# A change to a kernel

A Trainium2 kernel in raw Bass for eight cores. Each change is traced through the code before it is run; then its result is given, and at the end why.

## The inputs

From the reference program:

~~~python
kernel_name = 'mk_seq_preln_d1_jaxref_1024_cc2df4'
def setup_inputs(seed: int = 0):
    np.random.seed(seed)
    _w = jnp.asarray
    def _L0_attn_setup():
        import jax, jax.numpy as jnp
        import numpy as np
        N_EMBD = 1024
        N_HEAD = 16
        HEAD_SIZE = 64
        LN_EPS = 0.001
        key = jax.random.key(seed)
        ks = jax.random.split(key, 7)
        B, S, D, H, E = (4, 2048, N_EMBD, N_HEAD, HEAD_SIZE)
        x = jax.random.normal(ks[0], (B, S, D), dtype=jnp.float32)
        scale = 1.0 / np.sqrt(D)
        Wq = jax.random.normal(ks[1], (H, D, E), dtype=jnp.float32) * scale
        Wk = jax.random.normal(ks[2], (H, D, E), dtype=jnp.float32) * scale
        Wv = jax.random.normal(ks[3], (H, D, E), dtype=jnp.float32) * scale
        Wo = jax.random.normal(ks[4], (H * E, D), dtype=jnp.float32) * scale
        gamma = jnp.ones((D,), dtype=jnp.float32)
        beta = jnp.zeros((D,), dtype=jnp.float32)
        return {'x': x, 'Wq': Wq, 'Wk': Wk, 'Wv': Wv, 'Wo': Wo, 'gamma': gamma, 'beta': beta}
    _L0_attn_in = _L0_attn_setup()
    def _L0_ffn_setup():
        import jax, jax.numpy as jnp
        import numpy as np
        DIM = 1024
        HIDDEN = 3072
        SCALE = 1.0 / 127.0
        def _dequant(w_int, dtype):
            return w_int.astype(dtype) * jnp.asarray(SCALE, dtype)
        key = jax.random.key(seed)
        k_x, k_g, k_u, k_d = jax.random.split(key, 4)
        x = jax.random.normal(k_x, (4, 2048, DIM), dtype=jnp.float32)
        w_gate = jax.random.randint(k_g, (HIDDEN, DIM), -127, 128, dtype=jnp.int32)
        w_up = jax.random.randint(k_u, (HIDDEN, DIM), -127, 128, dtype=jnp.int32)
        w_down = jax.random.randint(k_d, (DIM, HIDDEN), -127, 128, dtype=jnp.int32)
        return {'x': x, 'w_gate': w_gate, 'w_up': w_up, 'w_down': w_down}
    _L0_ffn_in = _L0_ffn_setup()
    _d = {
        "L0_attn_x": _L0_attn_in["x"],
        "L0_attn_Wq": _L0_attn_in["Wq"],
        "L0_attn_Wk": _L0_attn_in["Wk"],
        "L0_attn_Wv": _L0_attn_in["Wv"],
        "L0_attn_Wo": _L0_attn_in["Wo"],
        "L0_attn_gamma": _L0_attn_in["gamma"],
        "L0_attn_beta": _L0_attn_in["beta"],
        "L0_ffn_w_gate": _L0_ffn_in["w_gate"],
        "L0_ffn_w_up": _L0_ffn_in["w_up"],
        "L0_ffn_w_down": _L0_ffn_in["w_down"],
    }
    _x0 = _d["L0_attn_x"]
    _d["L0_attn_x"] = jax.random.normal(jax.random.fold_in(jax.random.key(seed), 1), (16, 2048, 1024), dtype=_x0.dtype)
    del _x0
    return _d
~~~

## The kernel

This version passes the check below.

~~~python
import numpy as np
import concourse.bass as bass
import concourse.mybir as mybir
from concourse.alu_op_type import AluOpType
from concourse.bass_utils import run_bass_kernel_spmd
from collections import namedtuple
from contextlib import ExitStack
F32 = mybir.dt.float32
BF16 = mybir.dt.bfloat16
I32 = mybir.dt.int32
ACT = mybir.ActivationFunctionType
AX = mybir.AxisListType
ALU = AluOpType
NCORE = 8
B_TOT = 16
SEQ = 2048
D = 1024
NHC = 24
NCH = 8
LN_EPS_PRE = 1e-5
LN_EPS_3 = 1e-3
QRING = 8
ARING = 16
NPB = 4
FILL = [(x[:-1], int(x[-1])) for x in """q4 q5 q6 q7 k4 nq1 b0 b1 k5 b2 b3 k6 b4 b5 k7 b6 b7 v4 nk1 w0 w1
v5 v6 s1 v7 t0 t1 t2 t3 w2 w3 q0 q1 q2 q3 w4 w5 k0 nq0 k1 k2 k3 w6 w7 v0 nk0 v1 v2 s0 v3""".split()]
TICKS = {"q": 8, "k": 8, "v": 8, "w": 8, "b": 1, "nq": 1, "nk": 1, "t": 4, "s": 1}
LN1_STAT = {("w", 3): (2, 0), ("k", 1): (2, 1), ("q", 5): (1, 2), ("b", 7): (1, 3)}
LN1_R = {("q", 0): (2, 0), ("k", 2): (2, 1), ("q", 6): (1, 2), ("v", 4): (1, 3)}
LN1_Z = {("q", 1): (2, 0), ("k", 3): (2, 1), ("q", 7): (1, 2), ("nk", 1): (1, 3)}
LN3_A = {("v", 5): 0, ("q", 0): 1, ("k", 0): 2, ("w", 7): 3}
LN3_R = {("v", 5): 0, ("q", 1): 1, ("nq", 0): 2, ("w", 7): 3}
LN3_X = {("v", 7): 0, ("q", 2): 1, ("k", 1): 2, ("v", 0): 3}
LN2_S0 = {("t", 0): 0, ("q", 3): 1, ("k", 2): 2, ("v", 1): 3}
LN2_S1 = {("t", 1): 0, ("w", 4): 1, ("k", 3): 2, ("v", 2): 3}
LN2_R = {("t", 2): 0, ("w", 5): 1, ("w", 6): 2, ("s", 0): 3}
LN2_Z = {("t", 3): 0, ("k", 0): 1, ("w", 7): 2, ("v", 3): 3}
SEMS = """d_cf d_gb d_cb d_ce d_xin d_xr0 d_xr1 d_xr2 d_x1s0 d_x1s1 d_x1s2 d_z2s d_wo d_zi0 d_zi1
d_wd0 d_wd1 d_wd2 d_xf0 d_xf1 d_xf2 d_o0 d_o1 d_o2 ex sc av mk anc sln inv fmm fed fea sq bnd st1
rln r1 zd st3 r3 xb vs vx st2 r2 z2d tmm tev gmm umm silu hm dmm oadd""".split()
Sems = namedtuple("Sems", SEMS)
class Tally(dict):
    def __call__(self, name, k=1):
        self[name] = self.get(name, 0) + k
        return self[name]
    def now(self, name):
        return self.get(name, 0)
def ntiles(g):
    return 4 * (g % 4) + 4
def width(g, tau):
    j = tau - 4 * (g % 4)
    return (512, 0) if j <= 0 else (512 - 128 * j, 128 * j)
def first_step(g):
    return sum(8 * ntiles(c) for c in range(g))
NSTEP = first_step(NCH)
NDUO = NSTEP // 2
TILE_OF = [(g, pr, tau) for g in range(NCH) for pr in range(8) for tau in range(ntiles(g))]
def chunk_of(g, kind, i):
    if kind in ("b", "w"):
        return g - 1
    if kind == "t":
        return g + 1
    if kind in ("q", "k", "v"):
        return g if i >= 4 else g + 1
    return g if i == 1 else g + 1
def here(g, kind, i):
    return 0 <= chunk_of(g, kind, i) < NCH
def normed(g):
    return 1 <= g <= NCH
def portions(g):
    items = [(k, i, TICKS[k]) for k, i in FILL]
    if g < 0 or g >= NCH:
        return [[(k, i, 0, n) for k, i, n in items]]
    steps = [width(g, tau)[0] + 100 for _ in range(8) for tau in range(ntiles(g))]
    total, every = sum(n for _, _, n in items), sum(steps)
    out, done, at, pos, before = [], 0, 0, 0, 0
    for m in range(0, len(steps), 2):
        done += steps[m] + steps[m + 1]
        goal = -(-total * done // every)
        duo = []
        while at < len(items) and goal > before + pos:
            k, i, n = items[at]
            take = min(n - pos, goal - before - pos)
            duo.append((k, i, pos, pos + take))
            pos += take
            if pos == n:
                at, pos, before = at + 1, 0, before + n
        out.append(duo)
    return out
PORTIONS = {g: portions(g) for g in range(-1, NCH + 1)}
def ended(g, m):
    return [(kind, i) for kind, i, lo, hi in PORTIONS[g][m] if hi == TICKS[kind]]
def on_act(g, kind):
    return kind in ("q", "k", "v") and (g < 0 or g % 4 < 2 or (g % 4 == 2 and kind == "v"))
GROUPS = [(g, k, i) for g in range(-1, NCH + 1) for k, i in FILL if here(g, k, i)]
GROUP_NO = {key: f + 1 for f, key in enumerate(GROUPS)}
EMPTIED = [(0, 0)]
for _g, _k, _i in GROUPS:
    _d, _a = EMPTIED[-1]
    EMPTIED.append((_d, _a + 1) if on_act(_g, _k) else (_d + 1, _a))
def kent(seq, c, p):
    if seq == 0:
        return c * 8 + p
    return ((0, 1, 8, 9, 16, 17, 24, 25), (2, 3, 4, 5, 6, 7, 10, 11),
            (12, 13, 14, 15, 18, 19, 20, 21), (22, 23, 26, 27, 28, 29, 30, 31))[c][p]
def vent(seq, t, half):
    if seq == 0:
        return half * 16 + t
    if half == 0:
        return t if t < 4 else t + 4
    return 4 + t if t < 4 else 16 + t
def seq_of(c, kind, i):
    return 16 * c + 8 * (i // 4) + (4 if kind == "k" else 0) + i % 4
def norm_no(c, kind, i):
    return 4 * c + 2 * i + (1 if kind == "nk" else 0)
NORMS = sorted(((norm_no(chunk_of(g, k, i), k, i), (g, k, i)) for g, k, i in GROUPS if k in ("nq", "nk")))
def build_program():
    nc = bass.Bass("TRN2", target_bir_lowering=False, dynamic_dma_scratch_size=8192)
    dx = nc.dram_tensor("x", [2 * SEQ, D], F32, kind="ExternalInput")
    dwq = nc.dram_tensor("wq", [8, 128, D], F32, kind="ExternalInput")
    dwk = nc.dram_tensor("wk", [8, 128, D], F32, kind="ExternalInput")
    dwv = nc.dram_tensor("wv", [8, 128, D], F32, kind="ExternalInput")
    dwo = nc.dram_tensor("wo", [8, 128, D], F32, kind="ExternalInput")
    dwg = nc.dram_tensor("wg", [NHC, 128, D], I32, kind="ExternalInput")
    dwu = nc.dram_tensor("wu", [NHC, 128, D], I32, kind="ExternalInput")
    dwd = nc.dram_tensor("wd", [NHC, 128, D], I32, kind="ExternalInput")
    dgb = nc.dram_tensor("gb", [128, 2 * D], F32, kind="ExternalInput")
    dcb = nc.dram_tensor("cb", [128, 1384], F32, kind="ExternalInput")
    dcf = nc.dram_tensor("cf", [128, 138], F32, kind="ExternalInput")
    dx1 = nc.dram_tensor("x1", [2 * SEQ, D], F32, kind="Internal")
    dz2 = nc.dram_tensor("z2", [2 * SEQ, D], BF16, kind="Internal")
    dout = nc.dram_tensor("o", [2 * SEQ, D], F32, kind="ExternalOutput")
    base = 8320
    def at(name, shape, dtype, offset):
        return nc.alloc_sbuf_tensor_at(name, shape, dtype, offset=base + offset)
    wq = at("wq_s", [128, 8, 8, 128], BF16, 0)
    wk = at("wk_s", [128, 8, 8, 128], BF16, 16384)
    wv = at("wv_s", [128, 2, 8, 512], BF16, 32768)
    wo = at("wo_s", [128, 8, D], BF16, 49152)
    kb = at("kb", [128, 32, 512], BF16, 65536)
    vb = at("vb", [128, 32, 512], BF16, 98304)
    zt = at("zt", [128, 8, 512], BF16, 131072)
    qb = at("qb", [128, QRING, 512], BF16, 139264)
    an = at("an", [128, ARING, 512], BF16, 147456)
    gam = at("gam", [128, D], F32, 163840)
    bet = at("bet", [128, D], F32, 167936)
    xin = at("xin", [128, D], F32, 172032)
    zb = at("zb", [128, 4, D], BF16, 176128)
    xr = [at("xr%d" % i, [128, D], F32, 184320 + 4096 * i) for i in range(3)]
    yb = at("yb", [128, D], F32, 196608)
    z2b = at("z2b", [128, D], BF16, 200704)
    pb = [at("pb%d" % i, [128, 2, 512], BF16, 202752 + 2048 * i) for i in range(NPB)]
    inv = at("inv", [128, 512], BF16, 210944)
    sqb = at("sqb", [128, 4, 512], BF16, 211968)
    cb = at("cb_s", [128, 1384], BF16, 217088)
    cf = at("cf_s", [128, 138], F32, 219872)
    small = at("small", [128, 118], F32, 220448)
    spots = ([2048 * i for i in (0, 1, 2, 3, 8, 9, 10, 11, 16, 17, 18, 19)]
             + [2048 * i for i in (4, 5, 6, 7, 12, 13, 14, 15, 20, 21, 22, 23)] + [131072 + 2048 * i for i in range(4)]
             + [65536 + 1024 * e for e in (0, 8, 2, 4, 12, 14, 22, 26)]
             + [98304 + 1024 * e for e in (0, 2, 8, 10, 12, 14, 16, 18)]
             + [65536 + 1024 * e for e in (16, 24, 6, 10, 18, 20, 28, 30)]
             + [98304 + 1024 * e for e in (4, 6, 20, 22, 24, 26, 28, 30)]
             + [139264 + 2048 * i for i in range(4)] + [49152 + 2048 * i for i in range(8)])
    fw = [at("fw%d" % i, [128, D], BF16, spots[i]) for i in range(72)]
    wg, wu, wd = fw[0:48:2], fw[1:48:2], fw[48:72]
    hb = at("hb", [128, NHC, 512], BF16, 147456)
    z2t = [at("z2t%d" % i, [128, 8, 512], BF16, 172032 + 8192 * i) for i in range(2)]
    xf = [at("xf%d" % i, [128, D], F32, 188416 + 4096 * i) for i in range(3)]
    sg = [at("sg%d" % i, [128, 512], F32, 200704 + 2048 * i) for i in range(2)]
    zi = [at("zi%d" % i, [128, D], BF16, 204800 + 2048 * i) for i in range(2)]
    mask = cb[:, 0:128]
    ident = cb[:, 128:256]
    heads32 = cb[:, 256:288]
    head_a = cf[:, 134:138]
    head_b = cf[:, 0:4]
    neg16 = cf[:, 4:132]
    eps1 = cf[:, 132:133]
    eps3 = cf[:, 133:134]
    lnt = [[small[:, 2 * k + i:2 * k + i + 1] for i in range(2)] for k in range(3)]
    r3s = [small[:, 6 + i:7 + i] for i in range(2)]
    r2s = [small[:, 8 + i:9 + i] for i in range(2)]
    mv3 = [small[:, 10 + 2 * i:12 + 2 * i] for i in range(2)]
    mv2 = [small[:, 14 + 2 * i:16 + 2 * i] for i in range(2)]
    mv1 = [small[:, 18 + 2 * i:20 + 2 * i] for i in range(4)]
    qm = small[:, 26:28]
    km = small[:, 28:30]
    kn = small[:, 30:32]
    b2 = small[:, 32:34]
    bias = [small[:, 34 + 8 * i:42 + 8 * i] for i in range(2)]
    bexp = small[:, 50:66]
    r1s = [small[:, 66 + i:67 + i] for i in range(16)]
    bns = [small[:, 82 + 12 * k:94 + 12 * k] for k in range(3)]
    def onesw(pr):
        return cb[:, 295 - pr:359 - pr]
    def esel(pr):
        return cb[:, 360 + 128 * pr:488 + 128 * pr]
    def qent(g, p):
        return (8 * g + p) % QRING
    def aent(g, p):
        return (8 * g + p) % ARING
    def xbuf(c, i):
        return (xin, xr[0], xr[1], xr[2])[i] if c == 0 else xin
    def rows(dram, c, i):
        t = 4 * c + i
        return dram[128 * t:128 * t + 128, :]
    with ExitStack() as stack:
        ent = stack.enter_context
        s01 = ent(nc.psum_tensor("s01", [128, 2, 512], F32))
        s23 = ent(nc.psum_tensor("s23", [128, 2, 512], F32))
        p4 = ent(nc.psum_tensor("p4", [128, 512], F32))
        p5 = ent(nc.psum_tensor("p5", [128, 512], F32))
        p6 = ent(nc.psum_tensor("p6", [128, 512], F32))
        p7 = ent(nc.psum_tensor("p7", [128, 512], F32))
        spair = [s01, s23]
        fbank = [p6, p7]
        gbank = [s01[:, 0, :], s01[:, 1, :]]
        ubank = [s23[:, 0, :], s23[:, 1, :]]
        dbank = [p4, p5]
        S = Sems(*[ent(nc.semaphore(name)) for name in SEMS])
        d_w = [ent(nc.semaphore("d_w%d" % i)) for i in range(24)]
        d_x0 = [ent(nc.semaphore("d_x0_%d" % i)) for i in range(4)]
        d_xr = [S.d_xr0, S.d_xr1, S.d_xr2]
        d_x1s = [S.d_x1s0, S.d_x1s1, S.d_x1s2]
        d_zi = [S.d_zi0, S.d_zi1]
        d_wd = [S.d_wd0, S.d_wd1, S.d_wd2]
        d_xf = [S.d_xf0, S.d_xf1, S.d_xf2]
        d_o = [S.d_o0, S.d_o1, S.d_o2]
        with nc.Block() as blk0:
            every = list(S) + d_w + d_x0
            @blk0.vector
            def _(v0):
                for sem in every[0::4]:
                    v0.sem_clear(sem)
            @blk0.scalar
            def _(a0):
                for sem in every[1::4]:
                    a0.sem_clear(sem)
            @blk0.sync
            def _(y0):
                for sem in every[2::4]:
                    y0.sem_clear(sem)
            @blk0.gpsimd
            def _(g0):
                for sem in every[3::4]:
                    g0.sem_clear(sem)
        block = ent(nc.Block())
        @block.tensor
        def _(pe):
            n = Tally()
            pe.wait_ge(S.d_cf, 16)
            pe.wait_ge(S.d_cb, 16)
            def emptied(f):
                if on_act(*GROUPS[f - 1][:2]):
                    pe.wait_ge(S.fea, EMPTIED[f][1])
                else:
                    pe.wait_ge(S.fed, EMPTIED[f][0])
            def all_emptied(f):
                pe.wait_ge(S.fed, EMPTIED[f][0])
                if EMPTIED[f][1]:
                    pe.wait_ge(S.fea, EMPTIED[f][1])
            def project(w_of, rhs_of, lo, hi, bank):
                for dc in range(lo, hi):
                    for h in range(2):
                        r = slice(64 * h, 64 * h + 64)
                        last = pe.matmul(bank[r, :], w_of(dc)[:, r], rhs_of(dc), start=(dc == 0),
                                         stop=(dc == 7), tile_position=(0, 64 * h),
                                         skip_group_check=True)
                if hi == 8:
                    last.then_inc(S.fmm, 1)
            def fill(g, kind, i, lo, hi):
                if not here(g, kind, i):
                    return
                f = GROUP_NO[g, kind, i]
                if lo == 0 and f > 2:
                    emptied(f - 2)
                bank = fbank[f % 2]
                if kind in ("q", "k"):
                    w = wq if kind == "q" else wk
                    if lo == 0 and g <= 0 and chunk_of(g, kind, i) == 0:
                        pe.wait_ge(d_w[i + (8 if kind == "k" else 0)], 16)
                    if lo == 0 and (kind, i) == ("q", 0):
                        all_emptied(GROUP_NO[g, "t", 3])
                    project(lambda dc: w[:, i, dc, :], lambda dc: zt[:, dc, :], lo, hi, bank)
                elif kind == "v":
                    half, t = divmod(i, 4)
                    if lo == 0 and g <= 0 and chunk_of(g, kind, i) == 0:
                        for j in range(4):
                            pe.wait_ge(d_w[16 + 4 * half + j], 16)
                    project(lambda dc: zt[:, dc, 128 * t:128 * t + 128],
                            lambda dc: wv[:, half, dc, :], lo, hi, bank)
                elif kind == "w":
                    t, half = divmod(i, 2)
                    if lo == 0 and i == 0:
                        all_emptied(GROUP_NO[g, "b", 7])
                        if g == 1:
                            pe.wait_ge(S.d_wo, 128)
                    project(lambda p: an[:, aent(g - 1, p), 128 * t:128 * t + 128],
                            lambda p: wo[:, p, 512 * half:512 * half + 512], lo, hi, bank)
                elif kind == "b":
                    if i == 0:
                        pe.wait_ge(S.inv, g)
                        if g == 1:
                            pe.wait_ge(S.d_ce, 16)
                    for h in range(2):
                        r = slice(64 * h, 64 * h + 64)
                        last = pe.matmul(bank[r, :], esel(i)[:, r], inv[:], start=True, stop=True,
                                         tile_position=(0, 64 * h), skip_group_check=True)
                    last.then_inc(S.fmm, 1)
                elif kind in ("nq", "nk"):
                    pe.wait_ge(S.sq, 4 * norm_no(chunk_of(g, kind, i), kind, i) + 4)
                    for j in range(4):
                        last = pe.matmul(bank[32 * j:32 * j + 32, :], heads32, sqb[:, j, :], start=True,
                                         stop=True, tile_position=(0, 32 * j), skip_group_check=True)
                    last.then_inc(S.fmm, 1)
                elif kind == "s":
                    pe.wait_ge(S.vs, n("vs", 4 if chunk_of(g, kind, i) % 4 else 3))
                    pe.matmul(bank[:, 0:8], neg16, bexp[:, 8 * i:8 * i + 8], start=True,
                              stop=True).then_inc(S.fmm, 1)
                elif kind == "t":
                    if lo == 0:
                        pe.wait_ge(S.zd, 4 * (g + 1) + i + 1)
                    tb = bank[:].bitcast(BF16)
                    for dc in range(2 * lo, 2 * hi):
                        last = pe.transpose(tb[:, 128 * dc:128 * dc + 128],
                                            zb[:, i, 128 * dc:128 * dc + 128], ident)
                    if hi == 4:
                        last.then_inc(S.fmm, 1)
            def scores(step):
                g, pr, tau = TILE_OF[step]
                w, off = width(g, tau)
                if step == first_step(g):
                    all_emptied(GROUP_NO[g - 1, "v", 3])
                elif (pr, tau) == (4, 0):
                    all_emptied(GROUP_NO[g, "v", 7])
                if step >= 2:
                    pe.wait_ge(S.ex, step - 1)
                ke, qe, c = kent(g // 4, tau // 4, pr), qent(g, pr), 128 * (tau % 4)
                for h in range(2):
                    r = slice(64 * h, 64 * h + 64)
                    last = pe.matmul(spair[step % 2][:, h, 0:w], kb[r, ke, c:c + 128],
                                     qb[r, qe, off:off + w], start=True, stop=True,
                                     tile_position=(64 * h, 0), skip_group_check=True)
                last.then_inc(S.sc, 1)
            def values(t):
                g, pr, tau = TILE_OF[t]
                w, off = width(g, tau)
                pe.wait_ge(S.ex, t + 1)
                if tau >= 4 * (g % 4):
                    pe.wait_ge(S.mk, n("mk"))
                if tau == 0:
                    if t > 0:
                        pe.wait_ge(S.anc, 8 * g + pr)
                    if pr == 0 and g > 0:
                        pe.wait_ge(S.inv, g)
                end = tau == ntiles(g) - 1
                ve = vent(g // 4, tau, pr // 4)
                for h in range(2):
                    r = slice(64 * h, 64 * h + 64)
                    hc = 128 * (pr % 4) + 64 * h
                    pe.matmul(p4[r, off:off + w], vb[:, ve, hc:hc + 64], pb[t % NPB][:, h, 0:w],
                              start=(tau == 0), stop=end, tile_position=(0, 64 * h),
                              skip_group_check=True)
                for h in range(2):
                    r = slice(64 * h, 64 * h + 64)
                    last = pe.matmul(p5[r, off:off + w], onesw(pr), pb[t % NPB][:, h, 0:w],
                                     start=(pr == 0 and tau == 0), stop=(pr == 7 and end),
                                     tile_position=(0, 64 * h), skip_group_check=True)
                last.then_inc(S.av, 1)
            for kind, i, lo, hi in PORTIONS[-1][0]:
                fill(-1, kind, i, lo, hi)
            for g in range(NCH):
                for m, portion in enumerate(PORTIONS[g]):
                    step = first_step(g) + 2 * m
                    scores(step)
                    scores(step + 1)
                    for kind, i, lo, hi in portion:
                        fill(g, kind, i, lo, hi)
                    if step >= 2:
                        values(step - 2)
                        values(step - 1)
            for t in range(NSTEP - 2, NSTEP):
                values(t)
            for kind, i, lo, hi in PORTIONS[NCH][0]:
                fill(NCH, kind, i, lo, hi)
            def turn(c, i):
                pe.wait_ge(d_zi[i % 2], n("zi%d" % (i % 2), 16))
                if n("turn") > 2:
                    pe.wait_ge(S.tev, n.now("turn") - 2)
                elif n.now("turn") == 1:
                    all_emptied(len(GROUPS))
                tb = fbank[i % 2][:].bitcast(BF16)
                for dc in range(8):
                    last = pe.transpose(tb[:, 128 * dc:128 * dc + 128],
                                        zi[i % 2][:, 128 * dc:128 * dc + 128], ident)
                last.then_inc(S.tmm, 1)
            for i in range(4):
                turn(0, i)
            for c in range(NCH):
                pe.wait_ge(S.tev, 4 * (c + 1))
                for hc in range(NHC):
                    if c == 0:
                        pe.wait_ge(d_w[hc], 48)
                    if n("gate") > 2:
                        pe.wait_ge(S.silu, n.now("gate") - 2)
                    for dc in range(8):
                        last = pe.matmul(gbank[hc % 2], wg[hc][:, 128 * dc:128 * dc + 128],
                                         z2t[c % 2][:, dc, :], start=(dc == 0), stop=(dc == 7))
                    last.then_inc(S.gmm, 1)
                    if n.now("gate") > 2:
                        pe.wait_ge(S.hm, n.now("gate") - 2)
                    for dc in range(8):
                        last = pe.matmul(ubank[hc % 2], wu[hc][:, 128 * dc:128 * dc + 128],
                                         z2t[c % 2][:, dc, :], start=(dc == 0), stop=(dc == 7))
                    last.then_inc(S.umm, 1)
                for j in range(8):
                    t, half = divmod(j, 2)
                    if n("down") > 2:
                        pe.wait_ge(S.oadd, n.now("down") - 2)
                    for hc in range(NHC):
                        if j == 0:
                            pe.wait_ge(S.hm, NHC * c + hc + 1)
                            if c == 0 and hc % 8 == 0:
                                pe.wait_ge(d_wd[hc // 8], 128)
                        last = pe.matmul(dbank[j % 2][:], hb[:, hc, 128 * t:128 * t + 128],
                                         wd[hc][:, 512 * half:512 * half + 512], start=(hc == 0),
                                         stop=(hc == NHC - 1))
                    last.then_inc(S.dmm, 1)
                    if half == 1 and c + 1 < NCH:
                        turn(c + 1, t)
        @block.vector
        def _(v):
            n = Tally()
            v.wait_ge(S.d_cf, 16)
            def norm_stats(src, parts, half):
                st = v.bn_stats(parts[:, 6 * half:6 * half + 6], src[:, 512 * half:512 * half + 512])
                if half == 1:
                    st.then_inc(S.bnd, 1)
                    n("bnd")
            def norm_sums(parts, mv, done):
                v.wait_ge(S.bnd, n.now("bnd"))
                v.bn_aggr(mv, parts).then_inc(done, 1)
            def stats1(c, i):
                t = 4 * c + i
                if c == 0:
                    v.wait_ge(d_x0[i], 16)
                else:
                    v.wait_ge(S.d_xin, 16 * (t - 3))
                if t > 0:
                    v.wait_ge(S.st1, t)
                for half in range(2):
                    norm_stats(xbuf(c, i), bns[0], half)
                norm_sums(bns[0], mv1[t % 4], S.st1)
            def z_of(c, i):
                t = 4 * c + i
                v.wait_ge(S.r1, t + 1)
                if c > 0:
                    v.wait_ge(S.fmm, GROUP_NO[c - 2, "t", i])
                v.tensor_scalar(zb[:, i, :], xbuf(c, i)[:], mv1[t % 4][:, 0:1], r1s[t % 16],
                                ALU.subtract, ALU.mult).then_inc(S.zd, 1)
            def evac(g, kind, i):
                f = GROUP_NO[g, kind, i]
                c = chunk_of(g, kind, i)
                bank = fbank[f % 2]
                v.wait_ge(S.fmm, f)
                if kind == "q":
                    v.tensor_copy(qb[:, qent(c, i), :], bank[:]).then_inc(S.fed, 1)
                elif kind == "k":
                    v.tensor_copy(kb[:, kent(c // 4, c % 4, i), :], bank[:]).then_inc(S.fed, 1)
                elif kind == "v":
                    half, t = divmod(i, 4)
                    v.tensor_copy(vb[:, vent(c // 4, 4 * (c % 4) + t, half), :],
                                  bank[:]).then_inc(S.fed, 1)
                elif kind == "t":
                    v.tensor_copy(zt[:, :, 128 * i:128 * i + 128],
                                  bank[:].bitcast(BF16).rearrange("p (d t) -> p d t", d=8)
                                  ).then_inc(S.fed, 1)
                elif kind == "b":
                    a = an[:, aent(g - 1, i), :]
                    if i == 0:
                        v.wait_ge(S.anc, 8 * g)
                    v.tensor_tensor(a, a, bank[:], ALU.mult).then_inc(S.fed, 1)
                elif kind == "w":
                    half = i % 2
                    t = 4 * (g - 1) + i // 2
                    cols = slice(512 * half, 512 * half + 512)
                    if half == 0:
                        v.wait_ge(d_xr[t % 3], 16 * (t // 3 + 1))
                        if t > 0:
                            v.wait_ge(S.vx, 2 * t)
                            v.wait_ge(S.st3, t)
                    v.scalar_tensor_tensor(yb[:, cols], xr[t % 3][:, cols], r1s[t % 16], bank[:],
                                           ALU.mult, ALU.add).then_inc(S.fed, 1)
                    v.wait_ge(S.fed, EMPTIED[f][0])
                    norm_stats(yb, bns[1], half)
                    if half == 1:
                        norm_sums(bns[1], mv3[t % 2], S.st3)
                elif kind == "nq":
                    v.tensor_reduce(qm[:, i:i + 1], bank[:], AX.X, ALU.max).then_inc(S.fed, 1)
                elif kind == "nk":
                    j = slice(i, i + 1)
                    kk = kn if c % 4 else km
                    v.tensor_reduce(kk[:, j], bank[:], AX.X, ALU.max).then_inc(S.fed, 1)
                    v.wait_ge(S.fed, EMPTIED[f][0])
                    if c % 4:
                        v.tensor_tensor(km[:, j], km[:, j], kn[:, j], ALU.max).then_inc(S.vs, 1)
                        v.wait_ge(S.vs, n("vs"))
                    v.tensor_tensor(b2[:, j], qm[:, j], km[:, j], ALU.add).then_inc(S.vs, 1)
                    v.wait_ge(S.vs, n("vs"))
                    for h, head in enumerate((head_a, head_b)):
                        v.tensor_scalar(bexp[:, 8 * i + 4 * h:8 * i + 4 * h + 4], head, b2[:, j], None,
                                        ALU.mult).then_inc(S.vs, 1)
                    n("vs", 2)
                elif kind == "s":
                    v.tensor_reduce(bias[c % 2][:, 4 * i:4 * i + 4],
                                    bank[:, 0:8].rearrange("p (h c) -> p c h", h=2),
                                    AX.X, ALU.min).then_inc(S.fed, 1)
            def after(g, kind, i):
                key = (kind, i)
                if here(g, kind, i) and not on_act(g, kind):
                    evac(g, kind, i)
                if normed(g):
                    if key in LN3_A:
                        t = 4 * (g - 1) + LN3_A[key]
                        if t == 0:
                            v.wait_ge(S.d_gb, 32)
                        v.wait_ge(S.st3, t + 1)
                        v.scalar_tensor_tensor(yb[:], yb[:], mv3[t % 2][:, 0:1], gam[:], ALU.subtract,
                                               ALU.mult).then_inc(S.vx, 1)
                        n("vx")
                    if key in LN3_X:
                        t = 4 * (g - 1) + LN3_X[key]
                        v.wait_ge(S.r3, t + 1)
                        v.wait_ge(S.xb, t + 1)
                        v.wait_ge(S.vx, n.now("vx"))
                        v.scalar_tensor_tensor(xr[t % 3][:], yb[:], r3s[t % 2], xr[t % 3][:], ALU.mult,
                                               ALU.add).then_inc(S.vx, 1)
                        n("vx")
                    if key in LN2_S0:
                        t = 4 * (g - 1) + LN2_S0[key]
                        v.wait_ge(S.vx, 2 * (t + 1))
                        if t > 0:
                            v.wait_ge(S.st2, t)
                        norm_stats(xr[t % 3], bns[2], 0)
                    if key in LN2_S1:
                        t = 4 * (g - 1) + LN2_S1[key]
                        norm_stats(xr[t % 3], bns[2], 1)
                        norm_sums(bns[2], mv2[t % 2], S.st2)
                    if key in LN2_Z:
                        t = 4 * (g - 1) + LN2_Z[key]
                        v.wait_ge(S.r2, t + 1)
                        if t > 0:
                            v.wait_ge(S.d_z2s, 16 * t)
                        v.tensor_scalar(z2b[:], xr[t % 3][:], mv2[t % 2][:, 0:1], r2s[t % 2],
                                        ALU.subtract, ALU.mult).then_inc(S.z2d, 1)
                if key in LN1_STAT:
                    d, j = LN1_STAT[key]
                    if 1 <= g + d < NCH:
                        stats1(g + d, j)
                if key in LN1_Z:
                    d, j = LN1_Z[key]
                    if 1 <= g + d < NCH:
                        z_of(g + d, j)
            stats1(0, 0)
            for i in range(1, 4):
                stats1(0, i)
                z_of(0, i - 1)
            z_of(0, 3)
            for kind, i in ended(-1, 0):
                after(-1, kind, i)
            v.wait_ge(S.d_cb, 16)
            for m in range(NDUO + 2):
                if m >= 2:
                    t = 2 * m - 3
                    g, pr, tau = TILE_OF[t]
                    if tau == ntiles(g) - 1:
                        v.wait_ge(S.av, t + 1)
                        v.tensor_copy(an[:, aent(g, pr), :], p4[:]).then_inc(S.anc, 1)
                for t in (2 * m - 2, 2 * m - 1):
                    if 0 <= t < NSTEP:
                        g, pr, tau = TILE_OF[t]
                        if tau >= 4 * (g % 4):
                            v.wait_ge(S.ex, t + 1)
                            p = pb[t % NPB][:, :, 0:128]
                            v.tensor_tensor(p, p, mask.unsqueeze(1).broadcast_to([128, 2, 128]),
                                            ALU.mult).then_inc(S.mk, 1)
                if m < NDUO:
                    g = TILE_OF[2 * m][0]
                    for kind, i in ended(g, m - first_step(g) // 2):
                        after(g, kind, i)
            for kind, i in ended(NCH, 0):
                after(NCH, kind, i)
            for c in range(NCH):
                for hc in range(NHC):
                    v.wait_ge(S.silu, NHC * c + hc + 1)
                    v.wait_ge(S.umm, NHC * c + hc + 1)
                    if hc == 0 and c:
                        v.wait_ge(S.dmm, 8 * c)
                    elif hc == 0:
                        v.wait_ge(S.z2d, 4 * NCH)
                    v.tensor_tensor(hb[:, hc, :], sg[hc % 2][:], ubank[hc % 2],
                                    ALU.mult).then_inc(S.hm, 1)
                for j in range(8):
                    t, half = divmod(j, 2)
                    x = n("xf") - 1 if half == 0 else n.now("xf") - 1
                    if half == 0:
                        v.wait_ge(d_xf[x % 3], 16 * (x // 3 + 1))
                    v.wait_ge(S.dmm, 8 * c + j + 1)
                    y = xf[x % 3][:, 512 * half:512 * half + 512]
                    v.scalar_tensor_tensor(y, dbank[j % 2][:], 1.0 / (127.0 * 127.0), y, ALU.mult,
                                           ALU.add).then_inc(S.oadd, 1)
        @block.scalar
        def _(a):
            n = Tally()
            a.wait_ge(S.d_cf, 16)
            a.activation(lnt[0][0], eps1, ACT.Ln).then_inc(S.rln, 1)
            a.wait_ge(S.rln, n("rln"))
            def rsqrt(out, var, tmp, eps, done):
                a.activation(tmp, var, ACT.Ln, bias=eps, scale=1.0).then_inc(S.rln, 1)
                a.wait_ge(S.rln, n("rln"))
                a.activation(out, tmp, ACT.Exp, scale=-0.5).then_inc(done, 1)
            def r1_of(c, i):
                t = 4 * c + i
                a.wait_ge(S.st1, t + 1)
                rsqrt(r1s[t % 16], mv1[t % 4][:, 1:2], lnt[0][t % 2], eps1, S.r1)
            def evac(g, kind, i):
                f = GROUP_NO[g, kind, i]
                bank = fbank[f % 2]
                a.wait_ge(S.fmm, f)
                c = chunk_of(g, kind, i)
                if kind == "q":
                    out = qb[:, qent(c, i), :]
                elif kind == "k":
                    out = kb[:, kent(c // 4, c % 4, i), :]
                else:
                    half, t = divmod(i, 4)
                    out = vb[:, vent(c // 4, 4 * (c % 4) + t, half), :]
                a.activation(out, bank[:], ACT.Copy).then_inc(S.fea, 1)
            def after(g, kind, i):
                key = (kind, i)
                if here(g, kind, i) and on_act(g, kind):
                    evac(g, kind, i)
                if normed(g) and key in LN3_R:
                    t = 4 * (g - 1) + LN3_R[key]
                    a.wait_ge(S.st3, t + 1)
                    rsqrt(r3s[t % 2], mv3[t % 2][:, 1:2], lnt[1][t % 2], eps3, S.r3)
                if normed(g) and key in LN2_R:
                    t = 4 * (g - 1) + LN2_R[key]
                    a.wait_ge(S.st2, t + 1)
                    rsqrt(r2s[t % 2], mv2[t % 2][:, 1:2], lnt[2][t % 2], eps1, S.r2)
                if key in LN1_R:
                    d, j = LN1_R[key]
                    if 1 <= g + d < NCH:
                        r1_of(g + d, j)
            for i in range(4):
                r1_of(0, i)
            for kind, i in ended(-1, 0):
                after(-1, kind, i)
            for m in range(NDUO + 2):
                t = 2 * m - 3
                if m >= 2 and TILE_OF[t][1:] == (7, ntiles(TILE_OF[t][0]) - 1):
                    g = TILE_OF[t][0]
                    a.wait_ge(S.av, t + 1)
                    a.activation(p5[:], p5[:], ACT.Ln).then_inc(S.sln, 1)
                    a.wait_ge(S.sln, g + 1)
                    if g > 0:
                        a.wait_ge(S.fmm, GROUP_NO[g, "b", 7])
                    a.activation(inv[:], p5[:], ACT.Exp, scale=-1.0).then_inc(S.inv, 1)
                for step in (2 * m, 2 * m + 1):
                    if step < NSTEP:
                        g, pr, tau = TILE_OF[step]
                        w, off = width(g, tau)
                        if step == first_step(g):
                            a.wait_ge(S.fed, EMPTIED[GROUP_NO[g - 1, "s", 0]][0])
                        elif (pr, tau) == (4, 0):
                            a.wait_ge(S.fed, EMPTIED[GROUP_NO[g, "s", 1]][0])
                        a.wait_ge(S.sc, step + 1)
                        if step >= NPB:
                            a.wait_ge(S.av, step - NPB + 1)
                        a.activation(pb[step % NPB][:, :, 0:w], spair[step % 2][:, :, 0:w], ACT.Exp,
                                     bias=bias[g % 2][:, pr:pr + 1], scale=0.125).then_inc(S.ex, 1)
                if m < NDUO:
                    g = TILE_OF[2 * m][0]
                    for kind, i in ended(g, m - first_step(g) // 2):
                        after(g, kind, i)
            for kind, i in ended(NCH, 0):
                after(NCH, kind, i)
            def turned(c, i):
                a.wait_ge(S.tmm, n("turn"))
                a.activation(z2t[c % 2][:, :, 128 * i:128 * i + 128],
                             fbank[i % 2][:].bitcast(BF16).rearrange("p (d t) -> p d t", d=8),
                             ACT.Copy).then_inc(S.tev, 1)
            a.wait_ge(S.z2d, 4 * NCH)
            for k in range(3):
                a.wait_ge(d_x1s[k], 16 * len(range(k, 4 * NCH, 3)))
            for i in range(4):
                turned(0, i)
            for c in range(NCH):
                for hc in range(NHC):
                    k = NHC * c + hc
                    a.wait_ge(S.gmm, k + 1)
                    if k >= 2:
                        a.wait_ge(S.hm, k - 1)
                    a.activation(sg[hc % 2][:], gbank[hc % 2], ACT.Silu,
                                 scale=1.0 / 127.0).then_inc(S.silu, 1)
                if c + 1 < NCH:
                    for i in range(4):
                        turned(c + 1, i)
        @block.gpsimd
        def _(g_):
            g_.dma_start(cb[:, 0:360], dcb[:, 0:360]).then_inc(S.d_cb, 16)
            def heads_of(w, i):
                return w[:, i, :, :].rearrange("p a b -> p (a b)")
            g_.wait_ge(d_x0[1], 16)
            for half in range(2):
                for i in range(4 * half, 4 * half + 4):
                    g_.dma_start(heads_of(wq, i), dwq[i, :, :]).then_inc(d_w[i], 16)
                for i in range(4 * half, 4 * half + 4):
                    g_.dma_start(heads_of(wk, i), dwk[i, :, :]).then_inc(d_w[8 + i], 16)
                for i in range(4):
                    g_.dma_start(wv[:, half, 2 * i:2 * i + 2, :].rearrange("p a b -> p (a b)"),
                                 dwv[4 * half + i, :, :]).then_inc(d_w[16 + 4 * half + i], 16)
            g_.dma_start(cb[:, 360:1384], dcb[:, 360:1384]).then_inc(S.d_ce, 16)
            for i in range(8):
                g_.dma_start(wo[:, i, :], dwo[i, :, :]).then_inc(S.d_wo, 16)
            def after(g, kind, i):
                if here(g, kind, i) and kind in ("q", "k"):
                    j = seq_of(chunk_of(g, kind, i), kind, i)
                    if j >= 4:
                        g_.wait_ge(S.fmm, GROUP_NO[NORMS[j // 4 - 1][1]])
                    f = GROUP_NO[g, kind, i]
                    if on_act(g, kind):
                        g_.wait_ge(S.fea, EMPTIED[f][1])
                    else:
                        g_.wait_ge(S.fed, EMPTIED[f][0])
                    c = chunk_of(g, kind, i)
                    src = qb[:, qent(c, i), :] if kind == "q" else kb[:, kent(c // 4, c % 4, i), :]
                    g_.tensor_tensor(sqb[:, i % 4, :], src, src, ALU.mult).then_inc(S.sq, 1)
                if normed(g) and kind == "w" and i % 2:
                    t = 4 * (g - 1) + i // 2
                    if t == 0:
                        g_.wait_ge(S.d_gb, 32)
                    g_.wait_ge(S.fed, EMPTIED[GROUP_NO[g, kind, i]][0])
                    g_.tensor_tensor(xr[t % 3][:], xr[t % 3][:], bet[:], ALU.add).then_inc(S.xb, 1)
            def ffn_weight(b):
                if b < 48:
                    src = dwu if b % 2 else dwg
                    g_.dma_start(fw[b][:], src[b // 2, :, :]).then_inc(d_w[b // 2], 16)
                else:
                    g_.dma_start(fw[b][:], dwd[b - 48, :, :]).then_inc(d_wd[(b - 48) // 8], 16)
            for g in range(-1, NCH):
                if g == 7:
                    g_.wait_ge(S.fmm, GROUP_NO[6, "v", 3])
                    for b in range(12):
                        ffn_weight(b)
                for m in range(len(PORTIONS[g])):
                    for kind, i in ended(g, m):
                        after(g, kind, i)
                        if g == 7 and (kind, i) == ("v", 7):
                            g_.wait_ge(S.fmm, GROUP_NO[7, "v", 7])
                            for b in range(12, 28):
                                ffn_weight(b)
                    if g == 7 and m == 2 * ntiles(7):
                        g_.wait_ge(S.av, first_step(7) + 4 * ntiles(7))
                        for b in range(28, 44):
                            ffn_weight(b)
            g_.wait_ge(S.av, NSTEP)
            for b in range(44, 64):
                ffn_weight(b)
            for kind, i in ended(NCH, 0):
                after(NCH, kind, i)
            g_.wait_ge(S.fmm, GROUP_NO[NCH, "w", 7])
            for b in range(64, 72):
                ffn_weight(b)
        @block.sync
        def _(y):
            n = Tally()
            y.dma_start(cf[:], dcf[:, :]).then_inc(S.d_cf, 16)
            for i in range(4):
                y.dma_start(xbuf(0, i)[:], rows(dx, 0, i)).then_inc(d_x0[i], 16)
            def load_x(t):
                y.wait_ge(S.zd, 1 if t == 4 else t)
                if t < 4 * NCH:
                    y.dma_start(xin[:], rows(dx, 0, t)).then_inc(S.d_xin, 16)
            def load_xr(t):
                if t < 4 * NCH:
                    y.dma_start(xr[t % 3][:], rows(dx, 0, t)).then_inc(d_xr[t % 3], 16)
            load_x(4)
            y.wait_ge(S.zd, 4)
            for t in range(3):
                load_xr(t)
            for k in range(2):
                y.dma_start((gam, bet)[k][:], dgb[:, D * k:D * k + D]).then_inc(S.d_gb, 16)
            for g in range(-1, NCH + 1):
                for m in range(len(PORTIONS[g])):
                    for key in ended(g, m):
                        if normed(g) and key in LN3_X:
                            t = 4 * (g - 1) + LN3_X[key]
                            y.wait_ge(S.vx, 2 * (t + 1))
                            y.dma_start(rows(dx1, 0, t), xr[t % 3][:]).then_inc(d_x1s[t % 3], 16)
                        if normed(g) and key in LN2_Z:
                            t = 4 * (g - 1) + LN2_Z[key]
                            y.wait_ge(S.z2d, t + 1)
                            y.dma_start(rows(dz2, 0, t), z2b[:]).then_inc(S.d_z2s, 16)
                            y.wait_ge(d_x1s[t % 3], 16 * (t // 3 + 1))
                            load_xr(t + 3)
                        if key in LN1_Z:
                            d, j = LN1_Z[key]
                            if 1 <= g + d < NCH:
                                load_x(4 * (g + d) + j + 1)
            def load_zi(u):
                if u >= 2:
                    y.wait_ge(S.tmm, u - 1)
                if u < 4 * NCH:
                    y.dma_start(zi[u % 2][:], rows(dz2, 0, u)).then_inc(d_zi[u % 2], 16)
            def load_xf(u):
                if u < 4 * NCH:
                    y.dma_start(xf[u % 3][:], rows(dx1, 0, u)).then_inc(d_xf[u % 3], 16)
            y.wait_ge(S.d_z2s, 16 * 4 * NCH)
            for u in range(4):
                load_zi(u)
            for u in range(3):
                load_xf(u)
            for u in range(4 * NCH):
                if u + 4 < 4 * NCH:
                    load_zi(u + 4)
                y.wait_ge(S.oadd, 2 * (u + 1))
                y.dma_start(rows(dout, 0, u), xf[u % 3][:]).then_inc(d_o[u % 3], 16)
                if u + 3 < 4 * NCH:
                    y.wait_ge(d_o[u % 3], 16 * (u // 3 + 1))
                    load_xf(u + 3)
            for k in range(3):
                y.wait_ge(d_o[k], 16 * len(range(k, 4 * NCH, 3)))
    return nc
_NC_CACHE = [None]
def _host_inputs(inputs):
    x = np.asarray(inputs["L0_attn_x"], dtype=np.float32)
    m = {}
    def by_pair(w):
        w = np.asarray(w, dtype=np.float32).reshape(8, 2, 8, 128, 64)
        return np.ascontiguousarray(w.transpose(0, 3, 2, 1, 4).reshape(8, 128, D))
    m["wq"] = by_pair(inputs["L0_attn_Wq"])
    m["wk"] = by_pair(inputs["L0_attn_Wk"])
    wv = np.asarray(inputs["L0_attn_Wv"], dtype=np.float32).reshape(2, 8, 4, 2, 128, 64)
    m["wv"] = np.ascontiguousarray(wv.transpose(0, 2, 4, 3, 1, 5).reshape(8, 128, D))
    m["wo"] = np.ascontiguousarray(np.asarray(inputs["L0_attn_Wo"], dtype=np.float32).reshape(8, 128, D))
    gam = np.asarray(inputs["L0_attn_gamma"], dtype=np.float32)
    bet = np.asarray(inputs["L0_attn_beta"], dtype=np.float32)
    m["gb"] = np.ascontiguousarray(np.broadcast_to(np.concatenate([gam, bet])[None, :], (128, 2 * D)))
    def by_hidden(w):
        w = np.asarray(w).reshape(NHC, 128, 8, 128)
        return np.ascontiguousarray(w.transpose(0, 3, 2, 1).reshape(NHC, 128, D))
    m["wg"] = by_hidden(inputs["L0_ffn_w_gate"])
    m["wu"] = by_hidden(inputs["L0_ffn_w_up"])
    m["wd"] = np.ascontiguousarray(np.asarray(inputs["L0_ffn_w_down"]).T.reshape(NHC, 128, D))
    cbv = np.zeros((128, 1384), dtype=np.float32)
    cbv[:, 0:128] = np.triu(np.ones((128, 128), dtype=np.float32))
    cbv[:, 128:256] = np.eye(128, dtype=np.float32)
    cbv[0:64, 256:272] = 1.0
    cbv[64:128, 272:288] = 1.0
    cbv[:, 295] = 1.0
    cbv[:, 303:360] = 1.0
    for pr in range(8):
        cbv[pr, 360 + 128 * pr:424 + 128 * pr] = 1.0
        cbv[64 + pr, 424 + 128 * pr:488 + 128 * pr] = 1.0
    m["cb"] = cbv
    cfv = np.zeros((128, 138), dtype=np.float32)
    for j in range(4):
        cfv[32 * j, 134 + j] = 1.0
        cfv[32 * j + 16, j] = 1.0
    cfv[:, 4:132] = -1.0 / 16.0
    cfv[:, 132] = LN_EPS_PRE
    cfv[:, 133] = LN_EPS_3
    m["cf"] = cfv
    per_core_x = [np.ascontiguousarray(x[2 * c:2 * c + 2].reshape(2 * SEQ, D)) for c in range(NCORE)]
    return m, per_core_x
def kernel(**inputs):
    m, per_core_x = _host_inputs(inputs)
    if _NC_CACHE[0] is None:
        _NC_CACHE[0] = build_program()
    nc = _NC_CACHE[0]
    in_maps = []
    for c in range(NCORE):
        im = dict(m)
        im["x"] = per_core_x[c]
        in_maps.append(im)
    res = run_bass_kernel_spmd(nc, in_maps, core_ids=list(range(NCORE)))
    out = np.empty((B_TOT, SEQ, D), dtype=np.float32)
    for c in range(NCORE):
        out[2 * c:2 * c + 2] = res.results[c]["o"].reshape(2, SEQ, D)
    return out
~~~

## The check

Each version is built for the chip and then run in the instruction-level simulator with its race detector on. The run must end, and the outputs must be finite and agree with the reference within bounds. A version can fail by a data race, a semaphore race, a deadlock, NaN or inf, wrong values, a read of memory that it has not written, or a refusal by the build. The simulator fills memory that was never written with NaN and refuses most reads of bytes that still belong to an earlier tile.

## Change 1, to the kernel above

~~~diff
--- before.py
+++ after.py
@@ -22,19 +22,19 @@
 QRING = 8
 ARING = 16
 NPB = 4
-FILL = [(x[:-1], int(x[-1])) for x in """q4 q5 q6 q7 k4 nq1 b0 b1 k5 b2 b3 k6 b4 b5 k7 b6 b7 v4 nk1 w0 w1
-v5 v6 s1 v7 t0 t1 t2 t3 w2 w3 q0 q1 q2 q3 w4 w5 k0 nq0 k1 k2 k3 w6 w7 v0 nk0 v1 v2 s0 v3""".split()]
+FILL = [(x[:-1], int(x[-1])) for x in """q4 q5 q6 q7 b0 k4 nq1 k5 b1 k6 b2 k7 b3 v4 nk1 v5 s1 v6 b4 v7 b5
+t0 b6 t1 b7 t2 t3 w0 w1 q0 q1 w2 w3 q2 q3 k0 w4 w5 nq0 k1 k2 k3 w6 w7 v0 nk0 v1 v2 s0 v3""".split()]
 TICKS = {"q": 8, "k": 8, "v": 8, "w": 8, "b": 1, "nq": 1, "nk": 1, "t": 4, "s": 1}
-LN1_STAT = {("w", 3): (2, 0), ("k", 1): (2, 1), ("q", 5): (1, 2), ("b", 7): (1, 3)}
-LN1_R = {("q", 0): (2, 0), ("k", 2): (2, 1), ("q", 6): (1, 2), ("v", 4): (1, 3)}
-LN1_Z = {("q", 1): (2, 0), ("k", 3): (2, 1), ("q", 7): (1, 2), ("nk", 1): (1, 3)}
-LN3_A = {("v", 5): 0, ("q", 0): 1, ("k", 0): 2, ("w", 7): 3}
-LN3_R = {("v", 5): 0, ("q", 1): 1, ("nq", 0): 2, ("w", 7): 3}
-LN3_X = {("v", 7): 0, ("q", 2): 1, ("k", 1): 2, ("v", 0): 3}
-LN2_S0 = {("t", 0): 0, ("q", 3): 1, ("k", 2): 2, ("v", 1): 3}
-LN2_S1 = {("t", 1): 0, ("w", 4): 1, ("k", 3): 2, ("v", 2): 3}
-LN2_R = {("t", 2): 0, ("w", 5): 1, ("w", 6): 2, ("s", 0): 3}
-LN2_Z = {("t", 3): 0, ("k", 0): 1, ("w", 7): 2, ("v", 3): 3}
+LN1_STAT = {("q", 3): (2, 0), ("k", 3): (2, 1), ("q", 5): (1, 2), ("k", 6): (1, 3)}
+LN1_R = {("k", 0): (2, 0), ("w", 6): (2, 1), ("q", 6): (1, 2), ("k", 7): (1, 3)}
+LN1_Z = {("w", 4): (2, 0), ("w", 7): (2, 1), ("q", 7): (1, 2), ("v", 4): (1, 3)}
+LN3_A = {("q", 0): 0, ("q", 2): 1, ("nq", 0): 2, ("v", 0): 3}
+LN3_R = {("q", 0): 0, ("q", 2): 1, ("nq", 0): 2, ("v", 0): 3}
+LN3_X = {("q", 1): 0, ("q", 3): 1, ("k", 1): 2, ("v", 1): 3}
+LN2_S0 = {("w", 2): 0, ("k", 0): 1, ("k", 2): 2, ("v", 2): 3}
+LN2_S1 = {("w", 3): 0, ("w", 4): 1, ("k", 3): 2, ("s", 0): 3}
+LN2_R = {("w", 3): 0, ("w", 4): 1, ("k", 3): 2, ("s", 0): 3}
+LN2_Z = {("q", 2): 0, ("w", 5): 1, ("w", 6): 2, ("v", 3): 3}
 SEMS = """d_cf d_gb d_cb d_ce d_xin d_xr0 d_xr1 d_xr2 d_x1s0 d_x1s1 d_x1s2 d_z2s d_wo d_zi0 d_zi1
 d_wd0 d_wd1 d_wd2 d_xf0 d_xf1 d_xf2 d_o0 d_o1 d_o2 ex sc av mk anc sln inv fmm fed fea sq bnd st1
 rln r1 zd st3 r3 xb vs vx st2 r2 z2d tmm tev gmm umm silu hm dmm oadd""".split()
@@ -67,29 +67,33 @@
     return 0 <= chunk_of(g, kind, i) < NCH
 def normed(g):
     return 1 <= g <= NCH
+def ticks(g, kind, i):
+    return TICKS[kind] if here(g, kind, i) else min(2, TICKS[kind])
 def portions(g):
-    items = [(k, i, TICKS[k]) for k, i in FILL]
+    items = [(k, i, ticks(g, k, i)) for k, i in FILL]
     if g < 0 or g >= NCH:
         return [[(k, i, 0, n) for k, i, n in items]]
     steps = [width(g, tau)[0] + 100 for _ in range(8) for tau in range(ntiles(g))]
-    total, every = sum(n for _, _, n in items), sum(steps)
-    out, done, at, pos, before = [], 0, 0, 0, 0
+    left, every = sum(n for _, _, n in items), sum(steps)
+    out, at, pos = [], 0, 0
     for m in range(0, len(steps), 2):
-        done += steps[m] + steps[m + 1]
-        goal = -(-total * done // every)
+        room = -(-left * (steps[m] + steps[m + 1]) // every)
+        every -= steps[m] + steps[m + 1]
         duo = []
-        while at < len(items) and goal > before + pos:
+        while at < len(items) and room > 0:
             k, i, n = items[at]
-            take = min(n - pos, goal - before - pos)
+            take = min(n - pos, room)
             duo.append((k, i, pos, pos + take))
-            pos += take
+            pos, room, left = pos + take, room - take, left - take
             if pos == n:
-                at, pos, before = at + 1, 0, before + n
+                at, pos = at + 1, 0
+                if n == 1 and every > 0 and ntiles(g) > 4:
+                    break
         out.append(duo)
     return out
 PORTIONS = {g: portions(g) for g in range(-1, NCH + 1)}
 def ended(g, m):
-    return [(kind, i) for kind, i, lo, hi in PORTIONS[g][m] if hi == TICKS[kind]]
+    return [(kind, i) for kind, i, lo, hi in PORTIONS[g][m] if hi == ticks(g, kind, i)]
 def on_act(g, kind):
     return kind in ("q", "k", "v") and (g < 0 or g % 4 < 2 or (g % 4 == 2 and kind == "v"))
 GROUPS = [(g, k, i) for g in range(-1, NCH + 1) for k, i in FILL if here(g, k, i)]
@@ -332,7 +336,7 @@
                 if step == first_step(g):
                     all_emptied(GROUP_NO[g - 1, "v", 3])
                 elif (pr, tau) == (4, 0):
-                    all_emptied(GROUP_NO[g, "v", 7])
+                    all_emptied(GROUP_NO[g, "s", 1])
                 if step >= 2:
                     pe.wait_ge(S.ex, step - 1)
                 ke, qe, c = kent(g // 4, tau // 4, pr), qent(g, pr), 128 * (tau % 4)
@@ -348,6 +352,8 @@
                 pe.wait_ge(S.ex, t + 1)
                 if tau >= 4 * (g % 4):
                     pe.wait_ge(S.mk, n("mk"))
+                if (pr, tau) == (4, 4 * (g % 4)):
+                    all_emptied(GROUP_NO[g, "v", 7])
                 if tau == 0:
                     if t > 0:
                         pe.wait_ge(S.anc, 8 * g + pr)
~~~

### Trace

1. The diff, hunk by hunk.
 - `FILL` is reordered: b0–b7 spread among k, v and t; w0–w7 spread among q and k; s1 ahead of v6.
 - Ten `LN*` tables are rekeyed. They touch yb, xr, xin, zb, mv1–3, r1s–r3s, st1–3, vx, z2d, d_xr.
 - `ticks` shrinks absent items to at most 2 ticks. `portions` recomputes the room per duo and ends a duo after a one-tick item when `ntiles(g) > 4`. `ended` follows.
 - `scores` at (4,0) waits for s1 instead of v7. `values` gains a v7 wait at `(4, 4*(g%4))`.

2. Do all items still get issued and ended? In the last duo `every` is 0, so `every > 0` stops the break and room equals `left`. `ended` compares `hi` with the same `ticks`. For g=-1 an absent w4 ends at hi=2, so its LN1_Z key still runs.

3. Is s1 always issued before the scores at (4,0)? PE runs scores before that duo's fills, so s1 must end in an earlier duo or PE waits on its own later fill. Ticks through s1: 32 (q), then b0 33, k4 41, nq1 42, k5 50, b1 51, k6 59, b2 60, k7 68, b3 69, v4 77, nk1 78, v5 86, s1 87.
 - g=1: total 286, 32 duos, limit duo 16. Rooms are 11, 11, 10, then b0 in D3, nq1 D4, b1 D5, b2 D6, b3 D8, nk1 D9, s1 D10.
 - g=2: 48 duos, limit 24; s1 near D16.
 - g=3: 64 duos, limit 32; s1 near D20.
 - g=7: total 171+35=206, limit 32. Room is 4, or 2 in the narrow duo. b0 D8, nq1 D11, b1 D14, b2 D17, b3 D20, nk1 D23, s1 D26; v7 ends in D32.
 - g=0 (total 238) and g=4 have 16 duos, no breaks, and s1 at 37% or less.
 No cycle arises.

4. Does v7 precede its new wait? For g=7 the wait is in values of tile (4,12), PE duo 39; v7 is in D32. For g=4 it is tile (4,0), whose values follow the fills of duo 9; v7 (104 of 286) comes around duo 6. Earlier taus of pair 4 read older chunks' `vb` entries, and `vent` gives distinct entries, so the v7 evacuation does not meet them. The K side: `all_emptied(GROUP_NO[g,"s",1])` waits both fed and fea counts through s1, and k4–k7 and q4–q7 all precede s1.

5. Can b0 wait for an `inv` that PE itself holds up? `inv` of chunk g-1 needs `av` of its last tile, issued at the end of duo 0 of g. b0 in duo 0 would deadlock. At g=4 duo 0 has ceil(286·1096/13440)=24 ticks; b0 is tick 33, so duo 1. There scalar issues Ln and Exp before that duo's exps and needs `av` from duo 0 and the `fmm` of the earlier b7. Other g with b0 are later still. The vector `anc` copy likewise runs at that m before `after`.

6. Overwrites by the reorder.
 - zt: v7 precedes t0 and the t0 evacuation waits `fmm`, whose matmuls complete in program order per the Trainium skill's TensorE page.
 - an: w0 waits `all_emptied` of b7, which precedes w0; `inv` is rewritten only after fmm of b7.
 - qb[0..3]: q0 starts after tick 139 of 286, or 127 of 238 at g=0, when pair 0 is long finished; q3 is later than half. k0 and v0 are later again, so the g=3 to chunk 4 reuse of kb 0,1,8,9 and vb 0–3 touches finished pairs.

7. The yb chain: w0 w1, A0 at q0, X0 at q1, then w2 with `v.wait_ge(S.vx, 2 * t)` = 2. A1 at q2, X1 at q3, w4 waits 4. A2 at nq0, X2 at k1, w6 waits 6. A3 at v0, X3 at v1, next w0 waits 8. Every wait names an increment already issued on vector.

8. The LN2 chain: S0/S1/Z for tile 0 at w2/w3/q2, tile 1 at k0/w4/w5, tile 2 at k2/k3/w6, tile 3 at v2/s0/v3. bns[2] never has two open tiles: S1 precedes the next S0 and S0 waits `st2`. Scalar's R at w3, w4, k3, s0 waits `st2` from the same item on vector; vector asks for `r2` only at a later item. mv2 and r2s have two slots, and Z0 precedes S1 of tile 2. z2b is held by `d_z2s`.

9. xr: load 3 is issued by sync at q2 after `z2d` and `d_x1s`; its first use is w6, waiting `d_xr[0]` at 32. Loads 4, 5, 6 follow w5, w6, v3 and are used in the next g. No item on vector before those blocks sync.

10. k0, now ahead of w4 and w5, waits for fmm of nq0, which comes after them, so the xb of tile 2 waits for nq0. PE's nq0 needs four squares (q0–q3) and w4 emptied; vector at w4 and w5 asks for no new xb. X2 comes at k1, after nq0. This closes. X1 at q3 needs xb 2, behind the squares of q0 and q1, whose evacuations come earlier on their engines. k4 waits for nq1, which directly follows it on PE.

11. The LN1 chain in item order: stat/R/Z are q5/q6/q7, k6/k7/v4, q3/k0/w4, k3/w6/w7. xin holds one tile; sync reloads at each Z with `load_x` waiting `zd`. zb slots 0 and 1 are rewritten after t0 and t1 of the same g, guarded by `fmm`. t2 and t3 need zd from q7 and v4, both earlier. r1s is written at most 13 tiles ahead of its w read, under 16 slots.

12. r3s and mv3: R2 at nq0 waits st3=3, which follows X0 (w4 waited for vx 2). mv3[0] is rewritten at w5, after X0 had waited on `r3`. NCH: absent items still carry LN keys in order, and the single portion holds them all.

13. FFN weights at g=7: blocks 12–27 follow fmm of v7, the last reader of wv and zt and later than q7 and k7; blocks 28–43 follow `av` of pairs 0–3 at m=32.

14. Weighing: no fault was found. The riskiest change is the s1/v7 split with the breaks; it closes on s1 ending at D26 of limit 32 in g=7, with `all_emptied(GROUP_NO[g, "v", 7])` ahead of the diagonal values. The forecast is a pass.

Verdict before the run: it passes the check (chance of passing: 88 in 100).

### Result

The version passed the check. It also gave the right result on a Trainium2 chip.

## Why change 1 passed

A near version deadlocked:

~~~text
DeadlockException: Deadlock detected!
simulate(): machine quiescent with 5 timeline(s) still parked — deadlock:
  Core 0: DVE waits for PE, PE waits for ACT, ACT waits for DVE.
  Core 0: DVE is stuck at I-16666 (EventSemaphore, just before kernel.py:582): av (Sem126) is 14 and must be >= 16. PE I-893 (Matmult, kernel.py:370) would add 1, but comes 33 instructions after I-860, where PE is stuck; 625 more instructions would add to it.
[cut]
~~~

From that version to this one:

~~~diff
--- before.py
+++ after.py
@@ -23,5 +23,5 @@
 ARING = 16
 NPB = 4
-FILL = [(x[:-1], int(x[-1])) for x in """q4 q5 q6 q7 b0 k4 nq1 k5 b1 k6 b2 k7 b3 v4 nk1 v5 b4 v6 b5 v7 s1
+FILL = [(x[:-1], int(x[-1])) for x in """q4 q5 q6 q7 b0 k4 nq1 k5 b1 k6 b2 k7 b3 v4 nk1 v5 s1 v6 b4 v7 b5
 t0 b6 t1 b7 t2 t3 w0 w1 q0 q1 w2 w3 q2 q3 k0 w4 w5 nq0 k1 k2 k3 w6 w7 v0 nk0 v1 v2 s0 v3""".split()]
 TICKS = {"q": 8, "k": 8, "v": 8, "w": 8, "b": 1, "nq": 1, "nk": 1, "t": 4, "s": 1}
@@ -75,18 +75,18 @@
         return [[(k, i, 0, n) for k, i, n in items]]
     steps = [width(g, tau)[0] + 100 for _ in range(8) for tau in range(ntiles(g))]
-    total, every = sum(n for _, _, n in items), sum(steps)
-    out, done, at, pos, before = [], 0, 0, 0, 0
+    left, every = sum(n for _, _, n in items), sum(steps)
+    out, at, pos = [], 0, 0
     for m in range(0, len(steps), 2):
-        done += steps[m] + steps[m + 1]
-        goal = -(-total * done // every)
+        room = -(-left * (steps[m] + steps[m + 1]) // every)
+        every -= steps[m] + steps[m + 1]
         duo = []
-        while at < len(items) and goal > before + pos:
+        while at < len(items) and room > 0:
             k, i, n = items[at]
-            take = min(n - pos, goal - before - pos)
+            take = min(n - pos, room)
             duo.append((k, i, pos, pos + take))
-            pos += take
+            pos, room, left = pos + take, room - take, left - take
             if pos == n:
-                at, pos, before = at + 1, 0, before + n
-                if n == 1 and m + 2 < len(steps):
+                at, pos = at + 1, 0
+                if n == 1 and every > 0 and ntiles(g) > 4:
                     break
         out.append(duo)
@@ -337,5 +337,5 @@
                     all_emptied(GROUP_NO[g - 1, "v", 3])
                 elif (pr, tau) == (4, 0):
-                    all_emptied(GROUP_NO[g, "v", 7])
+                    all_emptied(GROUP_NO[g, "s", 1])
                 if step >= 2:
                     pe.wait_ge(S.ex, step - 1)
@@ -353,4 +353,6 @@
                 if tau >= 4 * (g % 4):
                     pe.wait_ge(S.mk, n("mk"))
+                if (pr, tau) == (4, 4 * (g % 4)):
+                    all_emptied(GROUP_NO[g, "v", 7])
                 if tau == 0:
                     if t > 0:
~~~

The place that broke is the start of pair 4, where PE runs `scores(step)` before that duo's fills. A group that `scores` waits for must therefore end in an earlier duo; this rule comes from the code.

In the near version the break after every one-tick item also applied to chunk 0, which has 16 duos. Recounted, its duos 2 to 10 end at ticks 33, 42, 51, 60, 69, 78, 87, 96 and 105, so v7 and s1 both fall in duo 10, while `scores` at (4,0) waits for v7 in duo 8.

The message fits. `av` is 14 because duo 7 issued tiles 12 and 13. DVE needs 16 for tile 15. From the `fea` wait of `scores(16)` the code issues 33 instructions up to the last matmul of tile 14: six for the rest of the two `scores`, 21 for v5, six for `values(14)`. That is the printed distance from I-860 to I-893, so PE sits on v7's `fea`. The wait of ACT is not printed; by the code it is the s1 count at step 16.

Here `ntiles(g) > 4` removes the breaks in chunk 0, so s1 (tick 87) ends in duo 5 and v7 (104) in duo 6. In chunk 7 the breaks remain: s1 ends in duo 26, and v7 only in the fills of duo 32, after that duo's scores. So `all_emptied(GROUP_NO[g, "s", 1])`, with the v7 wait moved to the values at (4,12) in duo 39, is needed there too. A version with only one of these edits was not run.

The trace in hindsight. The forecast was right. Step 3 decided it, and its recounts hold: s1 in duos 10, 16, 20 and 26 for g = 1, 2, 3 and 7. Step 4 closes the moved v7 wait.

One detail is false and one is loose. Step 12 says "w4 waited for vx 2"; w4 is tile 2, so `2 * t` gives 4, as step 7 has it, and the conclusion survives. Step 4 puts v7 of g=4 "around duo 6"; the rooms 24, 13, 24, 13, 24, 13 reach tick 111 in duo 5, so v7 at 104 ends there.

The pass bears out steps 7 and 10, the yb order and Pool's square chain, for the simulator, and the right chip result supports them there. No step rested on left-out lines.

To carry over. When a schedule generator gains early breaks, or a wait on a scheduled group sits ahead of that duo's fills, recount per chunk the duo in which the group ends, and compare it with the duo of the wait on each engine that waits for it.
